# A change to a kernel

A Trainium2 kernel in raw Bass. Each change is traced through the code before it is run; then its result is given, and at the end why.

## The inputs

From the reference program:

~~~python
kernel_name = 'mk_adaln_attn_ffn_d1_seqx_r4_e64c4a'
~~~

The reference program's inputs, by name, type and shape:

~~~text
x: float32 [4, 512, 512]
fside_BxSxS_0: float32 [4, 512, 512]
cond_512: float32 [4, 128]
L0_cond_w: float32 [512]
L0_cond_u: float32 [512]
L0_attn_W_in: float32 [512, 512]
L0_attn_b_in: float32 [512]
L0_attn_W_decay: float32 [512, 512]
L0_attn_b_decay: float32 [512]
L0_attn_W_gate: float32 [512, 512]
L0_attn_b_gate: float32 [512]
L0_attn_W_out: float32 [512, 512]
L0_attn_b_out: float32 [512]
L0_attn_decay_bias: float32 [512]
L0_cond2_w: float32 [512]
L0_cond2_u: float32 [512]
L0_ffn_Wg: float32 [512, 8]
L0_ffn_w1: float32 [8, 512, 2048]
L0_ffn_w2: float32 [8, 2048, 512]
~~~

## The kernel

This version passes the check below. Parts that the changes do not touch are left out, as marked.

~~~python
from contextlib import ExitStack
import math
import concourse.bass as bass
from concourse import mybir
F32 = mybir.dt.float32
F32R = mybir.dt.float32r
BF16 = mybir.dt.bfloat16
I32 = mybir.dt.int32
U32 = mybir.dt.uint32
ALU = mybir.AluOpType
ACT = mybir.ActivationFunctionType
AX = mybir.AxisListType
P = 128
B, T, C = 4, 512, 512
CT = C // P
TT = T // P
NE, DFF, TOPK = 8, 2048, 2
CAP = math.ceil(1.25 * B * T * TOPK / NE)
ST = CAP // P
ROW = C + NE + 1
NO_TOKEN = 1 << 20
CAPV, DEN_MIN = 30.0, 1e-8
FT = DFF // P
FC = 4
NC = FT // FC
PIECES = 2 * FC
W1C, W2C, U1C, U2C, BIN, BGATE, BOUT, BDEC, DBIAS = range(9)
GATE_TILES = [(0, e) for e in range(CT)] + [(m, e) for e in range(CT) for m in (1, 2)]
IN_PSUM = 2
Z_COPIES = len(GATE_TILES) - IN_PSUM
def first_batch(b):
    return isinstance(b, int) and b == 0
def at_least(b, n):
    return not isinstance(b, int) or b >= n
class Steps:
    def __init__(self, eng, sem, base):
        self.eng, self.sem, self.base, self.n = eng, sem, base, 0
    def mark(self, ins):
        ins.then_inc(self.sem, 1)
        self.n += 1
    def wait(self):
        self.eng.wait_ge(self.sem, self.base + self.n)
    def do(self, ins):
        self.mark(ins)
        self.wait()
def build_program(nc, x, fside, cond, w1c, u1c, W_in, b_in, W_decay, b_decay, W_gate, b_gate,
                  W_out, b_out, decay_bias, w2c, u2c, Wg, w1, w2, out):
    slots = nc.dram_tensor("slots", ((NE + 1) * CAP, ROW), F32, kind="Internal").ap()
    out_rows = out.rearrange("b t c -> (b t) c")
    with ExitStack() as ctx:
        def sb(name, shape, dt=F32):
            return ctx.enter_context(nc.sbuf_tensor(name, shape, dt))
# ... lines 53 to 55 left out
        with ExitStack() as early:
            cond_buffers = [early.enter_context(nc.sbuf_tensor(name, [P, 4, T], F32))
                            for name in ("scaled", "k_and_exp_k", "euk", "eukv", "sums_even", "sums_odd")]
        with ExitStack() as early:
            gate_parts = [early.enter_context(nc.sbuf_tensor(name, [P, CT, C], F32R)) for name in (
# ... lines 61 to 63 left out
        load_sems = [ctx.enter_context(nc.semaphore(name)) for name in (
# ... lines 65 to 73 left out
def load_chunk(sp, sems, raw1, raw2, w1, w2, e, c):
    hidden = slice(c * FC * P, (c + 1) * FC * P)
    sp.dma_start(raw1, w1[bass.ds(e, 1), :, hidden].rearrange("o (t p) f -> p (o t) f", p=P)).then_inc(sems[c % 2], 16)
    sp.dma_start(raw2, w2[bass.ds(e, 1), hidden, :].rearrange("o (t p) n -> p (o t) n", p=P)).then_inc(sems[c % 2], 16)
def load_slot_rows(sp, sem, rows, slots, e):
    sp.dma_start(rows[:], slots[bass.ds(e * CAP, CAP)].rearrange("(i p) c -> p i c", p=P)).then_inc(sem, 16)
def pieces(place):
    raw1, raw2, w1h, w1l, w2h, w2l = place
    return ([(raw1[:, n], w1h[:, n], w1l[:, n]) for n in range(CT)] +
            [(raw2[:, n], w2h[:, n], w2l[:, n]) for n in range(FC)])
def weight_high(nc, piece, s_wh):
    raw, high, _ = piece
    nc.scalar.activation(high, raw, ACT.Copy).then_inc(s_wh, 1)
def weight_low(nc, piece, s_wl):
    raw, high, low = piece
    nc.vector.tensor_tensor(low, raw, high.bitcast(F32), ALU.subtract).then_inc(s_wl, 1)
def conditioning_and_routing(nc, ctx, ident, counts, rows, cond_buffers, gate_parts, place0, load_sems,
# ... lines 91 to 93 left out
    def sb(name, shape, dt=F32):
        return ctx.enter_context(nc.sbuf_tensor(name, shape, dt))
    def ps(name, shape, dt=F32):
        return ctx.enter_context(nc.psum_tensor(name, shape, dt))
    def sem(name):
        return ctx.enter_context(nc.semaphore(name))
# ... lines 100 to 103 left out
    token_no = sb("token_no", [P, B * TT], U32)
    vec = sb("vec", [P, 9, CT])
    wm = sb("wm", [P, 4, CT, C])
    wg = sb("wg", [P, CT, NE])
# ... lines 108 to 117 left out
    xT = sb("xT", [P, 2, CT, T])
    kT = cond_buffers[1][:, 0:2]
    ek = cond_buffers[1][:, 2:4]
    ekv = sb("ekv", [P, 2, T])
    euk, eukv = (cond_buffers[n][:].rearrange("p (r c) t -> p r c t", r=2) for n in (2, 3))
    sums = [cond_buffers[n][:].rearrange("p (c n) t -> p c n t", c=2) for n in (4, 5)]
    scaled = cond_buffers[0][:].rearrange("p (c n) t -> p c n t", c=2)
# ... lines 125 to 146 left out
    dest = sb("dest", [P, 2, TT], U32)
    ps_f = ps("ps_f", [P, T])
    ps_x = ps("ps_x", [P, T])
    ps_mm = ps("ps_mm", [P, 3, T])
    bank = lambda e: ps_x[:] if e == 1 else ps_mm[:, (0, None, 1, 2)[e], :]
    ps_to = ps("ps_to", [P, C])
    row_bank = lambda i, banks: (ps_to, ps_x)[i % banks]
    ps_small = ps("ps_small", [P, 512])
    ps_logit = ps_small[:, 0:32].rearrange("p (i e) -> p i e", i=TT)
    ps_pos = ps_small[:, 32:64].rearrange("p (i e) -> p i e", i=TT)
    ps_count = ps_small[:, 64:72]
    ps_decay = ps("ps_decay", [P, 512])[:, 0:B * 2 * CT]
    s_vec, s_w, s_f_in, s_x_in = sem("vec_in"), sem("w_in"), sem("f_in"), sem("x_in")
    s_init, s_x2_out, s_x2_free, s_disp = sem("slots_init"), sem("x2_out"), sem("x2_rows_free"), sem("dispatched")
    s_pool_setup, s_template, s_consts = sem("pool_setup"), sem("template"), sem("consts_ready")
    s_setup_v, s_setup_a = sem("setup_dve"), sem("setup_act")
    s_f_tp, s_x_tp, s_k, s_xT = sem("f_transposed"), sem("x_transposed"), sem("k_ready"), sem("xT_ready")
    s_caps, s_ek, s_euk, s_ekv, s_eukv = sem("caps_ready"), sem("ek_ready"), sem("euk_ready"), sem("ekv_ready"), sem("eukv_ready")
    s_bwd, s_scaled, s_den, s_ln, s_rec, s_newton, s_ratio = (
        sem("bwd_done"), sem("scaled_ready"), sem("den_ready"), sem("ln_ready"), sem("recip_ready"),
        sem("newton_ready"), sem("ratio_ready"))
    s_own = sem("numerator_own_term")
    s_gh, s_gl = sem("gate_operands_high"), sem("gate_operands_low")
    s_fold, s_vt = sem("fold_steps"), sem("vectors_transposed")
    s_sig1, s_r1, s_mm, s_z, s_gates = sem("sig1_ready"), sem("r1_ready"), sem("mm_done"), sem("z_ready"), sem("gates_ready")
    s_rec_steps, s_y, s_wo, s_x2, s_sig2, s_r2 = (
        sem("recurrence_steps"), sem("y_ready"), sem("wout_done"), sem("x2_ready"), sem("sig2_ready"), sem("r2_ready"))
    s_to, s_ev_x2, s_ev_r2, s_logit = sem("rows_transposed"), sem("x2_rows_ready"), sem("r2_rows_ready"), sem("logits_done")
    s_route, s_shift, s_pexp, s_sel, s_pos, s_dest, s_count = (
        sem("route_steps"), sem("shift_ready"), sem("prob_exp"), sem("sel_ready"), sem("pos_done"), sem("dest_ready"), sem("count_done"))
    N_V = 9
    N_VEC = N_V + 1
    ROUTE_STEPS = 17 + 2 * TT
    vec_cond = z_gate[:, 0, :]
    vec_rows = z_gate[0:N_V * CT, 1, 0:P]
    block = ctx.enter_context(nc.Block())
    def gate_piece(n):
        which, dt = divmod(n, CT)
        high, low = gate_parts[2 * which:2 * which + 2]
        raw = r1T[:, (B - 1) % 2, dt, :] if which == 0 else wm[:, which, dt, :]
        return raw, high[:, dt], low[:, dt]
    def col(b, c, ct):
        return bass.ds(b * (2 * CT) + (c * CT + ct), 1)
    @block.sync
    def _(sp):
        def load_f(b):
            sp.dma_start(f_rows[:], fside[bass.ds(b, 1)].rearrange("o (i p) c -> p (o i) c", p=P)).then_inc(s_f_in, 16)
        def load_x(b):
            sp.dma_start(x_rows, x[bass.ds(b, 1)].rearrange("o (i p) c -> p (o i) c", p=P)).then_inc(s_x_in, 16)
        def store(b):
            sp.wait_ge(s_ev_x2, TT * (b + 1))
            sp.dma_start(out_rows[bass.ds(b * T, T)].rearrange("(i p) c -> p i c", p=P), x2_rows[:]).then_inc(s_x2_out, 16)
            sp.wait_ge(s_x2_out, 16 * (b + 1))
            sp.sem_inc(s_x2_free, 1)
        def load_w(n):
            sp.dma_start(wm[:, n], (W_in, W_decay, W_gate, W_out)[n].rearrange("(t p) n -> p t n", p=P)).then_inc(s_w, 16)
        def clear_slots(first, last):
            for e in range(first, last):
                sp.dma_start(slots[e * CAP:(e + 1) * CAP, :].rearrange("(p i) c -> p i c", i=ST),
                             r2_rows[:, 0:1, :].to_broadcast([P, ST, ROW])).then_inc(s_init, 16)
        sp.sem_inc(s_x2_free, 1)
        sp.dma_start(vec_cond[:], cond.rearrange("b d -> (b d)").partition_broadcast(P)).then_inc(s_vec, 16)
        for n, vector in ((W1C, w1c), (W2C, w2c), (U1C, u1c), (U2C, u2c), (BIN, b_in), (BGATE, b_gate),
                          (BOUT, b_out), (BDEC, b_decay), (DBIAS, decay_bias)):
            sp.dma_start(vec_rows[n * CT:(n + 1) * CT, :], vector.rearrange("(t p) -> t p", p=P)).then_inc(s_vec, 16)
        load_f(0)
        load_x(0)
        load_w(0)
        load_w(1)
        sp.wait_ge(s_f_tp, CT)
        load_f(1)
        load_w(2)
        load_w(3)
        sp.dma_start(wg[:], Wg.rearrange("(t p) e -> p t e", p=P)).then_inc(s_w, 16)
        sp.wait_ge(s_x_tp, CT)
        load_x(1)
        sp.wait_ge(s_template, 2)
        clear_slots(1, NE // 2)
        for b in range(2, B):
            sp.wait_ge(s_f_tp, b * CT)
            load_f(b)
            sp.wait_ge(s_x_tp, b * CT)
            load_x(b)
            if b == 2:
                clear_slots(NE // 2, NE + 1)
        store(0)
        sp.wait_ge(s_f_tp, B * CT)
        load_f(B - 1)
        with sp.Fori(1, B - 1) as b:
            store(b)
        sp.wait_ge(s_mm, len(GATE_TILES) * B)
        load_chunk(sp, load_sems, place0[0][:], place0[1][:], w1, w2, 0, 0)
        store(B - 1)
        sp.wait_ge(s_x_tp, B * CT)
        sp.wait_ge(s_disp, 16 * (1 + TT * TOPK * B))
        for i in range(ST):
            sp.dma_start(rows[:, i], slots[i * P:(i + 1) * P]).then_inc(load_sems[5 + i] if i < ST - 1 else load_sems[2], 16)
        sp.wait_ge(s_f_in, 16 * (B + 1))
        sp.wait_ge(s_x2_out, 16 * B)
        sp.wait_ge(s_init, 16 * NE)
    @block.gpsimd
    def _(pool):
        g = nc.gpsimd
        setup = Steps(pool, s_pool_setup, 0)
        setup.mark(g.memset(ident[:], 0.0))
        setup.mark(g.memset(lower[:], 1.0))
        setup.do(g.memset(ones[:], 1.0))
        setup.mark(g.affine_select(out=ident[:], in_=ident[:], compare_op=ALU.not_equal, fill=1.0, base=0,
                                   pattern=[[-1, P]], channel_multiplier=1))
        setup.mark(g.affine_select(out=lower[:], in_=lower[:], compare_op=ALU.is_gt, fill=0.0, base=0,
                                   pattern=[[1, P]], channel_multiplier=-1))
        setup.mark(g.iota(expert_no[:], [[0, TT], [1, NE]], base=0, channel_multiplier=0,
                          allow_small_or_imprecise_dtypes=True))
        setup.mark(g.iota(slot_base[:], [[0, TT], [CAP, NE]], base=0, channel_multiplier=0,
                          allow_small_or_imprecise_dtypes=True))
        setup.mark(g.iota(token_no[:], [[P, B * TT]], base=0, channel_multiplier=1))
        g.memset(carry[:], 0.0).then_inc(s_consts, 1)
        def products(u, ct):
            r = ct % 2
            pool.wait_ge(s_ek, u + 1)
            if not isinstance(u, int) or u >= 2:
                pool.wait_ge(s_den, u - 1)
            g.tensor_tensor(ekv[:, r], ek[:, r], kT[:, r], ALU.mult).then_inc(s_ekv, 1)
            pool.wait_ge(s_euk, u + 1)
            g.tensor_tensor(eukv[:, r, 0], euk[:, r, 0], kT[:, r], ALU.mult)
            g.tensor_tensor(eukv[:, r, 1], euk[:, r, 1], kT[:, r], ALU.mult).then_inc(s_eukv, 1)
        def newton(u, ct):
            r = ct % 2
            pool.wait_ge(s_den, u + 1)
            pool.wait_ge(s_eukv, u + 1)
            for c in range(2):
                g.tensor_tensor(sums[r][:, c, 0], sums[r][:, c, 0], eukv[:, r, c], ALU.add).then_inc(s_own, 1)
                pool.wait_ge(s_rec, 2 * u + c + 1)
                pool.wait_ge(s_own, 2 * u + c + 1)
                g.tensor_tensor(sums[r][:, c, 1], sums[r][:, c, 1], recip0[:, c], ALU.mult)
                g.tensor_tensor(sums[r][:, c, 0], sums[r][:, c, 0], recip0[:, c], ALU.mult).then_inc(s_newton, 1)
        def conditioning(b):
            for s in range(CT + 1):
                if s >= 1:
                    newton(b * CT + (s - 1), s - 1)
                if s < CT:
                    products(b * CT + (s + 1), (s + 1) % CT)
        def dispatch(b):
            pool.wait_ge(s_dest, b + 1)
            pool.wait_ge(s_init, 16 * NE)
            pool.wait_ge(s_disp, 16 * (1 + TT * TOPK * b))
            for i in range(TT):
                pool.wait_ge(s_ev_r2, TT * b + i + 1)
                pool.nop(nofuse=True)
                for k in range(TOPK):
                    pool.indirect_dma_start(
                        out=slots, out_offset=bass.IndirectOffsetOnAxis(ap=dest[:, k, i:i + 1], axis=0),
                        in_=r2_rows[:, i, :], in_offset=None, bounds_check=NE * CAP - 1, oob_is_err=False,
                    ).then_inc(s_disp, 16)
        products(0, 0)
        pool.wait_ge(s_template, 2)
        pool.dma_start(slots[0:CAP, :].rearrange("(p i) c -> p i c", i=ST),
                       r2_rows[:, 0:1, :].to_broadcast([P, ST, ROW])).then_inc(s_disp, 16)
        conditioning(0)
        conditioning(1)
        with pool.Fori(2, B) as b:
            conditioning(b)
            dispatch(b - 2)
        dispatch(B - 2)
        dispatch(B - 1)
        pool.wait_ge(s_disp, 16 * (1 + TT * TOPK * B))
    @block.tensor
    def _(pe):
        def transpose_f(b, ct):
            u = b * CT + ct
            if ct == 0:
                pe.wait_ge(s_f_in, 16 * (b + 1))
            if not (isinstance(u, int) and u == 0):
                pe.wait_ge(s_k, u)
            for i in range(TT):
                last = nc.tensor.transpose(ps_f[:, i * P:(i + 1) * P], f_rows[:, i, ct * P:(ct + 1) * P], ident[:])
            last.then_inc(s_f_tp, 1)
        def transpose_x(b, ct):
            if ct == 0:
                pe.wait_ge(s_x_in, 16 * (b + 1))
                if at_least(b, 2):
                    pe.wait_ge(s_ev_x2, TT * (b - 1))
            if not (first_batch(b) and ct == 0):
                pe.wait_ge(s_xT, b * CT + ct)
            for i in range(TT):
                last = nc.tensor.transpose(ps_x[:, i * P:(i + 1) * P], x_rows[:, i, ct * P:(ct + 1) * P], ident[:])
            last.then_inc(s_x_tp, 1)
        def gate(b, k):
            m, e = GATE_TILES[k]
            if k == 0:
                pe.wait_ge(s_r1, b + 1)
            if k < 3 and at_least(b, 1):
                pe.wait_ge(s_x2, CT * (b - 1) + (1, 3, 4)[k])
            if k >= 3:
                pe.wait_ge(s_z, Z_COPIES * b + k - 2)
            if isinstance(b, int) and b == B - 1 and k >= CT:
                pe.wait_ge(s_gl, 3 * CT)
                high, low = gate_parts[2 * m], gate_parts[2 * m + 1]
                column = slice(e * P, (e + 1) * P)
                for dt in range(CT):
                    nc.tensor.matmul(ps_mm[:, k % 3, :], high[:, dt, column], gate_parts[0][:, dt], start=(dt == 0), stop=False)
                    nc.tensor.matmul(ps_mm[:, k % 3, :], high[:, dt, column], gate_parts[1][:, dt], start=False, stop=False)
                    last = nc.tensor.matmul(ps_mm[:, k % 3, :], low[:, dt, column], gate_parts[0][:, dt], start=False, stop=(dt == CT - 1))
                last.then_inc(s_mm, 1)
                return
            for dt in range(CT):
                last = nc.tensor.matmul(ps_mm[:, k % 3, :], wm[:, m, dt, e * P:(e + 1) * P],
                                        r1T[:, bass.ds(b % 2, 1), dt, :].rearrange("p o t -> p (o t)"),
                                        start=(dt == 0), stop=(dt == CT - 1))
            last.then_inc(s_mm, 1)
        def project(b, x_done):
            for dt in range(CT):
                pe.wait_ge(s_y, CT * b + dt + 1)
                for e in range(CT):
                    if dt == 0 and e == 1:
                        pe.wait_ge(s_xT, CT * x_done)
                    if dt == 0 and e == 2:
                        pe.wait_ge(s_gates, CT * (b + 1))
                    last = nc.tensor.matmul(bank(e), wm[:, 3, dt, e * P:(e + 1) * P], z_gate[:, dt, :],
                                            start=(dt == 0), stop=(dt == CT - 1))
                    if dt == CT - 1:
                        last.then_inc(s_wo, 1)
        def x2_row(b, i):
            if i < 2:
                pe.wait_ge(s_x2, CT * (b + 1))
            else:
                pe.wait_ge(s_ev_x2, TT * b + i - 1)
            for ct in range(CT):
                last = nc.tensor.transpose(row_bank(i, 2)[:, ct * P:(ct + 1) * P], z_dec[:, ct, i * P:(i + 1) * P], ident[:])
            last.then_inc(s_to, 1)
        def r2_row(b, i, banks):
            if i < banks:
                pe.wait_ge(s_r2, b + 1)
                pe.wait_ge(s_ev_x2, TT * (b + 1))
            else:
                pe.wait_ge(s_ev_r2, TT * b + i + 1 - banks)
            for ct in range(CT):
                last = nc.tensor.transpose(row_bank(i, banks)[:, ct * P:(ct + 1) * P], sig[:, ct, i * P:(i + 1) * P], ident[:])
            last.then_inc(s_to, 1)
        def logits(b):
            pe.wait_ge(s_r2, b + 1)
            for i in range(TT):
                for ct in range(CT):
                    last = nc.tensor.matmul(ps_logit[:, i, :], sig[:, ct, i * P:(i + 1) * P], wg[:, ct, :],
                                            start=(ct == 0), stop=(ct == CT - 1))
            last.then_inc(s_logit, 1)
        def places(b):
            pe.wait_ge(s_sel, b + 1)
            for i in range(TT):
                nc.tensor.matmul(ps_pos[:, i, :], lower[:], sel[:, i, :], start=True, stop=False)
                for j in range(i):
                    nc.tensor.matmul(ps_pos[:, i, :], ones[:], sel[:, j, :], start=False, stop=False)
                last = nc.tensor.matmul(ps_pos[:, i, :], ones[:], carry[:], start=False, stop=True)
            last.then_inc(s_pos, 1)
        def step(b, cond, gates, tail):
            banks = 1 if gates else 2
            if cond:
                transpose_f(b, 1)
            if tail:
                project(b - 2, b if cond else B)
            if cond:
                transpose_f(b, 2)
            for k in range(len(GATE_TILES)):
                if gates:
                    gate(b - 1, k)
                if tail and k < TT:
                    x2_row(b - 2, k)
                if tail and k == 5:
                    logits(b - 2)
                if tail and 5 <= k <= 8:
                    r2_row(b - 2, k - 5, banks)
                if cond and k == 2:
                    transpose_f(b, 3)
                if cond and k == 5:
                    transpose_f(b + 1, 0)
                if cond and 6 <= k <= 9:
                    transpose_x(b, k - 6)
                if tail and k == (9 if gates else 6):
                    places(b - 2)
        pe.wait_ge(s_pool_setup, 8)
        pe.wait_ge(s_vec, 16 * N_VEC)
        nc.tensor.transpose(ps_small[:, 0:N_V * CT], vec_rows, ident[0:N_V * CT, 0:N_V * CT]).then_inc(s_vt, 1)
        transpose_f(0, 0)
        step(0, True, False, False)
        pe.wait_ge(s_consts, 2)
        pe.wait_ge(s_w, 16 * 5)
        step(1, True, True, False)
        with pe.Fori(2, B) as b:
            step(b, True, True, True)
        step(B, False, True, True)
        step(B + 1, False, False, True)
        pe.wait_ge(s_dest, B)
        nc.tensor.matmul(ps_count, ones[:], carry[:], start=True, stop=True).then_inc(s_count, 1)
    @block.scalar
    def _(act):
        a = nc.scalar
        def copy_f(b, ct):
            u = b * CT + ct
            act.wait_ge(s_f_tp, u + 1)
            if at_least(u, 2):
                act.wait_ge(s_eukv, u - 1)
            a.activation(kT[:, ct % 2], ps_f[:], ACT.Copy).then_inc(s_k, 1)
        def copy_x(b, ct):
            act.wait_ge(s_x_tp, b * CT + ct + 1)
            if ct == 0 and at_least(b, 2):
                act.wait_ge(s_x2, CT * (b - 1))
            act.nop(nofuse=True)
            a.activation(xT[:, bass.ds(b % 2, 1), ct, :], ps_x[:].rearrange("p (o t) -> p o t", o=1),
                         ACT.Copy).then_inc(s_xT, 1)
        def exps(b, ct):
            u, r = b * CT + ct, ct % 2
            act.wait_ge(s_caps, u + 1)
            a.activation(ek[:, r], ek[:, r], ACT.Exp).then_inc(s_ek, 1)
            a.activation(euk[:, r], euk[:, r], ACT.Exp).then_inc(s_euk, 1)
        def scale(b, ct):
            u, r = b * CT + ct, ct % 2
            if at_least(u, 1):
                act.wait_ge(s_den, u)
            for c in range(2):
                act.wait_ge(s_bwd, 2 * u + c + 1)
                a.activation(scaled[:, c, :, 1:T], sums[r][:, c, :, 1:T], ACT.Copy,
                             scale=one_md2[:, col(b, c, ct)]).then_inc(s_scaled, 1)
        def first_reciprocal(b, ct):
            u, r = b * CT + ct, ct % 2
            act.wait_ge(s_den, u + 1)
            if not isinstance(b, int) or u >= 1:
                act.wait_ge(s_newton, 2 * u)
            for c in range(2):
                a.activation(recip0[:, c], sums[r][:, c, 1], ACT.Ln).then_inc(s_ln, 1)
            for c in range(2):
                act.wait_ge(s_ln, 2 * u + c + 1)
                a.activation(recip0[:, c], recip0[:, c], ACT.Exp, scale=-1.0).then_inc(s_rec, 1)
        def gate_source(k):
            m, e = GATE_TILES[k]
            return (z_in, z_dec, z_gate)[m], (vec[:, BIN, e:e + 1], bdec[:, e:e + 1], vec[:, BGATE, e:e + 1])[m], e
        def gate_sum(b, k):
            if k == 0 and at_least(b, 1):
                act.wait_ge(s_wo, CT * b)
            if k == CT and at_least(b, 1):
                act.wait_ge(s_to, 2 * TT * (b - 1) + TT)
                act.wait_ge(s_sig2, b)
            z, bias, e = gate_source(k)
            act.wait_ge(s_mm, 12 * b + k + 1)
            a.activation(z[:, e], ps_mm[:, k % 3, :], ACT.Identity, bias=bias).then_inc(s_z, 1)
        def inputs(b):
            act.wait_ge(s_z, Z_COPIES * b + CT)
            a.activation(z_in[:], z_in[:], ACT.Silu)
        def gate_functions(b):
            act.wait_ge(s_z, Z_COPIES * (b + 1))
            for k in range(CT, len(GATE_TILES)):
                z, bias, e = gate_source(k)
                if k < Z_COPIES:
                    last = a.activation(z[:, e], z[:, e], ACT.Sigmoid)
                else:
                    act.wait_ge(s_mm, 12 * b + k + 1)
                    last = a.activation(z[:, e], ps_mm[:, k % 3, :], ACT.Sigmoid, bias=bias)
                if GATE_TILES[k][0] == 2:
                    last.then_inc(s_gates, 1)
        def sigmoid_x(b):
            act.wait_ge(s_xT, CT * (b + 1))
            if at_least(b, 1):
                act.wait_ge(s_r1, b)
            if at_least(b, 2):
                act.wait_ge(s_to, 2 * TT * (b - 1))
            act.nop(nofuse=True)
            a.activation(sig[:], xT[:, bass.ds(b % 2, 1)].rearrange("p o c t -> p (o c) t"), ACT.Sigmoid).then_inc(s_sig1, 1)
        def sigmoid_x2(b, r1_done):
            act.wait_ge(s_x2, CT * (b + 1))
            act.wait_ge(s_r1, r1_done)
            a.activation(sig[:], z_dec[:], ACT.Sigmoid).then_inc(s_sig2, 1)
        def x2_row(b, i):
            if i == 0:
                act.wait_ge(s_x2_free, b + 1)
            act.wait_ge(s_to, 2 * TT * b + i + 1)
            a.activation(x2_rows[:, i], row_bank(i, 2)[:], ACT.Copy).then_inc(s_ev_x2, 1)
        def r2_row(b, i, banks):
            if i == 0:
                act.wait_ge(s_init, 16 * NE)
                act.wait_ge(s_disp, 16 * (1 + TT * TOPK * b))
            act.wait_ge(s_to, 2 * TT * b + TT + i + 1)
            a.activation(r2_rows[:, i, 0:C], row_bank(i, banks)[:], ACT.Copy).then_inc(s_ev_r2, 1)
        def probabilities(b):
            act.wait_ge(s_shift, b + 1)
            a.activation(pe_[:], pe_[:], ACT.Exp).then_inc(s_pexp, 1)
        def step(b, cond, gates, tail):
            banks = 1 if gates else 2
            def sums_of(ks):
                if gates:
                    for k in ks:
                        gate_sum(b - 1, k)
            def unit(s):
                if cond:
                    copy_f(b if s + 1 < CT else b + 1, (s + 1) % CT)
                    if s >= 1:
                        first_reciprocal(b, s - 1)
                    scale(b, s)
                    exps(b if s + 1 < CT else b + 1, (s + 1) % CT)
            if cond:
                act.preload_act_table_set("natural_log_exp_and_others")
            if gates and not cond:
                act.wait_ge(s_ratio, 2 * B * CT)
                act.wait_ge(s_eukv, B * CT + 1)
                act.wait_ge(s_w, 16 * 5)
                act.wait_ge(s_r1, B)
                for n in range(3 * CT):
                    raw, high, _ = gate_piece(n)
                    a.activation(high, raw, ACT.Copy).then_inc(s_gh, 1)
            unit(0)
            sums_of([0])
            if tail and gates:
                x2_row(b - 2, 0)
            unit(1)
            sums_of([1])
            if tail and gates:
                x2_row(b - 2, 1)
            if tail:
                sigmoid_x2(b - 2, b if cond else B)
                act.preload_act_table_set("natural_log_exp_and_others")
            if tail and not gates:
                x2_row(b - 2, 0)
                x2_row(b - 2, 1)
            sums_of([2])
            if tail:
                x2_row(b - 2, 2)
            unit(2)
            for k in (3, 4, 5, 6):
                sums_of([k])
                if tail and k == 3:
                    x2_row(b - 2, k)
                if tail and k >= 5:
                    r2_row(b - 2, k - 5, banks)
            if cond:
                copy_x(b, 0)
            unit(3)
            for k in (7, 8):
                sums_of([k])
                if tail:
                    r2_row(b - 2, k - 5, banks)
                if cond:
                    copy_x(b, k - 6)
            if tail:
                probabilities(b - 2)
            if cond:
                first_reciprocal(b, CT - 1)
            if gates:
                inputs(b - 1)
            sums_of([9])
            if cond:
                copy_x(b, CT - 1)
            if gates:
                gate_functions(b - 1)
            if cond:
                sigmoid_x(b)
        act.wait_ge(s_setup_v, 1)
        setup = Steps(act, s_setup_a, 0)
        setup.do(a.activation(ew[:], vec[:, W1C:W2C + 1, :], ACT.Exp))
        setup.do(a.activation(ew[:], ew[:], ACT.Exp, scale=-1.0))
        act.wait_ge(s_setup_v, 2)
        setup.do(a.activation(tf[:], tf[:], ACT.Sigmoid))
        act.preload_act_table_set("natural_log_exp_and_others")
        copy_f(0, 0)
        exps(0, 0)
        act.wait_ge(s_consts, 2)
        step(0, True, False, False)
        step(1, True, True, False)
        with act.Fori(2, B) as b:
            step(b, True, True, True)
        step(B, False, True, True)
        step(B + 1, False, False, True)
        act.wait_ge(load_sems[0], 32)
        for piece in pieces(place0):
            weight_high(nc, piece, load_sems[3])
    @block.vector
    def _(dve):
        v = nc.vector
        d0 = lambda b, c, ct, n: ps_decay[:, col(b, c, ct)].to_broadcast([P, n])
        def caps(b, ct):
            u, r = b * CT + ct, ct % 2
            dve.wait_ge(s_k, u + 1)
            if at_least(u, 2):
                dve.wait_ge(s_den, u - 1)
            v.tensor_scalar(ek[:, r], kT[:, r], CAPV, None, ALU.min)
            for c in range(2):
                last = v.tensor_scalar(euk[:, r, c], kT[:, r], vec[:, U1C + c, ct:ct + 1], CAPV, ALU.add, ALU.min)
            last.then_inc(s_caps, 1)
        setup = Steps(dve, s_setup_v, 0)
        dve.wait_ge(s_vt, 1)
        setup.do(v.tensor_copy(vec[:].rearrange("p n t -> p (n t)"), ps_small[:, 0:N_V * CT]))
        dve.wait_ge(s_vec, 16 * N_VEC)
        setup.mark(v.tensor_reduce(tf[:], vec_cond.rearrange("p (b d) -> p b d", b=B), AX.X, ALU.add))
        setup.mark(v.tensor_tensor(bdec[:], vec[:, BDEC], vec[:, DBIAS], ALU.add))
        dve.wait_ge(s_setup_a, 3)
        setup.mark(v.tensor_scalar(half_tf[:], tf[:], 0.5, 0.5, ALU.mult, ALU.add))
        setup.mark(v.tensor_scalar(neg_scale[:], tf[:], 0.2, 0.8, ALU.mult, ALU.add))
        setup.wait()
        setup.mark(v.tensor_scalar(neg_scale[:], neg_scale[:], -1.0, None, ALU.mult))
        for b in range(B):
            setup.mark(v.tensor_scalar(decay[:, b * 2 * CT:(b + 1) * 2 * CT], ew[:].rearrange("p c t -> p (c t)"),
                                       half_tf[:, b:b + 1], None, ALU.mult))
        caps(0, 0)
        setup.wait()
        setup.mark(v.tensor_copy(ps_decay, decay[:]))
        setup.mark(v.tensor_scalar(one_m[:], decay[:], -1.0, 1.0, ALU.mult, ALU.add))
        setup.wait()
        v.scalar_tensor_tensor(out=one_md2[:], in0=decay[:], scalar=1.0, in1=one_m[:], op0=ALU.add,
                               op1=ALU.mult).then_inc(s_consts, 1)
        v.memset(r2_rows[:, 0], 0.0).then_inc(s_template, 1)
        dve.wait_ge(s_template, 1)
        v.memset(r2_rows[:, 0, C + NE:ROW].bitcast(U32), NO_TOKEN).then_inc(s_template, 1)
        def backward(b, ct):
            u, r = b * CT + ct, ct % 2
            dve.wait_ge(s_ekv, u + 1)
            if at_least(u, 2):
                dve.wait_ge(s_ratio, 2 * (u - 1))
            for c in range(2):
                v.tensor_tensor_scan(sums[r][:, c, 1, ::-1], d0(b, c, ct, T), ek[:, r, ::-1], 0.0, ALU.mult, ALU.add)
                v.tensor_tensor_scan(sums[r][:, c, 0, ::-1], d0(b, c, ct, T), ekv[:, r, ::-1], 0.0, ALU.mult, ALU.add).then_inc(s_bwd, 1)
        def fold(b, ct):
            u, r = b * CT + ct, ct % 2
            steps = Steps(dve, s_fold, 4 * u)
            for c in range(2):
                dve.wait_ge(s_scaled, 2 * u + c + 1)
                for n in range(2):
                    s = sums[r][:, c, n]
                    ins = v.tensor_tensor_scan(s[:, 1:T], d0(b, c, ct, T - 1), scaled[:, c, n, 1:T], s[:, 0:1], ALU.mult, ALU.add)
                    if n == 1:
                        steps.mark(ins)
            steps.wait()
            steps.mark(v.tensor_tensor(sums[r][:, 0, 1], sums[r][:, 0, 1], euk[:, r, 0], ALU.add))
            steps.mark(v.tensor_tensor(sums[r][:, 1, 1], sums[r][:, 1, 1], euk[:, r, 1], ALU.add))
            steps.wait()
            v.tensor_scalar(sums[r][:, :, 1], sums[r][:, :, 1], DEN_MIN, None, ALU.max).then_inc(s_den, 1)
        def ratio(b, ct, c):
            u, r = b * CT + ct, ct % 2
            dve.wait_ge(s_newton, 2 * u + c + 1)
            if ct == 0 and at_least(b, 2):
                dve.wait_ge(*((s_mm, 12 * (b - 1)) if c == 0 else (s_r2, b - 1)))
            v.scalar_tensor_tensor(out=(r1T, ratio2)[c][:, bass.ds(b % 2, 1), ct, :],
                                   in0=sums[r][:, c, 1].rearrange("p (o t) -> p o t", o=1), scalar=2.0,
                                   in1=sums[r][:, c, 0].rearrange("p (o t) -> p o t", o=1),
                                   op0=ALU.subtract, op1=ALU.mult).then_inc(s_ratio, 1)
        def first_out(b):
            dve.wait_ge(s_sig1, b + 1)
            dve.wait_ge(s_ratio, 2 * CT * (b + 1) - 1)
            r1 = r1T[:, bass.ds(b % 2, 1)].rearrange("p o c t -> p (o c) t")
            v.scalar_tensor_tensor(out=r1, in0=r1, scalar=neg_scale[:, bass.ds(b, 1)], in1=sig[:],
                                   op0=ALU.mult, op1=ALU.mult).then_inc(s_r1, 1)
        def recurrence(b):
            steps = Steps(dve, s_rec_steps, 2 * CT * b)
            for e in range(CT):
                dve.wait_ge(s_gates, CT * b + e + 1)
                steps.do(v.scalar_tensor_tensor(out=z_in[:, e], in0=z_dec[:, e], scalar=1.0, in1=z_in[:, e],
                                                op0=ALU.subtract, op1=ALU.mult))
                steps.do(v.tensor_tensor_scan(z_in[:, e], z_dec[:, e], z_in[:, e], 0.0, ALU.mult, ALU.subtract))
                v.tensor_tensor(z_gate[:, e], z_gate[:, e], z_in[:, e], ALU.mult).then_inc(s_y, 1)
        def residual(b):
            for e in range(CT):
                dve.wait_ge(s_wo, CT * b + e + 1)
                if e == 0:
                    dve.wait_ge(s_y, CT * (b + 1))
                v.scalar_tensor_tensor(out=z_dec[:, e:e + 1], in0=bank(e).rearrange("p (o t) -> p o t", o=1), scalar=vec[:, BOUT, e:e + 1],
                                       in1=xT[:, bass.ds(b % 2, 1), e, :], op0=ALU.add, op1=ALU.add).then_inc(s_x2, 1)
        def second_out(b):
            dve.wait_ge(s_sig2, b + 1)
            v.scalar_tensor_tensor(out=sig[:], in0=ratio2[:, bass.ds(b % 2, 1)].rearrange("p o c t -> p (o c) t"),
                                   scalar=neg_scale[:, bass.ds(b, 1)], in1=sig[:],
                                   op0=ALU.mult, op1=ALU.mult).then_inc(s_r2, 1)
        bc = lambda ap: ap.to_broadcast([P, TT, NE])
        def select(b, st):
            dve.wait_ge(s_logit, b + 1)
            st.do(v.tensor_copy(logit[:], ps_logit))
            dve.nop(nofuse=True)
            for i in range(TT):
                st.mark(v.max(top[:, i], logit[:, i]))
            st.wait()
            v.tensor_tensor(pe_[:], logit[:], bc(top[:, :, 0:1]), ALU.subtract).then_inc(s_shift, 1)
            for i in range(TT):
                st.mark(v.max_index(top_i[:, i], top[:, i], logit[:, i]))
            st.wait()
            st.do(v.tensor_copy(top_f[:], top_i[:]))
            for k in range(TOPK):
                st.mark(v.tensor_tensor(oh[:, k], expert_no[:], bc(top_f[:, :, k:k + 1]), ALU.is_equal))
            st.wait()
            v.tensor_tensor(sel[:], oh[:, 0], oh[:, 1], ALU.add).then_inc(s_sel, 1)
            dve.wait_ge(s_sel, b + 1)
            st.mark(v.tensor_reduce(sel_sum[:], sel[:].rearrange("p i e -> p e i"), AX.X, ALU.add))
        def place(b, st):
            dve.wait_ge(s_init, 16 * NE)
            dve.wait_ge(s_disp, 16 * (1 + TT * TOPK * b))
            st.mark(v.tensor_copy(r2_rows[:, :, C + NE:ROW].bitcast(U32),
                                  token_no[:, bass.ds(b * TT, TT)].rearrange("p (i o) -> p i o", o=1)))
            dve.wait_ge(s_pexp, b + 1)
            st.do(v.tensor_reduce(psum_[:], pe_[:], AX.X, ALU.add))
            st.do(v.reciprocal(psum_[:], psum_[:]))
            st.mark(v.tensor_tensor(r2_rows[:, :, C:C + NE], pe_[:], bc(psum_[:].rearrange("p (i o) -> p i o", o=1)), ALU.mult))
            dve.wait_ge(s_pos, b + 1)
            st.do(v.tensor_scalar(slot_t[:], ps_pos, float(CAP), float(NO_TOKEN), ALU.is_ge, ALU.mult))
            st.do(v.tensor_tensor(slot_f[:], ps_pos, slot_t[:], ALU.add))
            st.do(v.tensor_tensor(slot_f[:], slot_f[:], slot_base[:], ALU.add))
            for k in range(TOPK):
                st.do(v.tensor_tensor(slot_t[:], slot_f[:], oh[:, k], ALU.mult))
                st.do(v.tensor_reduce(dest_f[:, k], slot_t[:], AX.X, ALU.add))
            st.do(v.tensor_tensor(carry[:], carry[:], sel_sum[:], ALU.add))
            dve.wait_ge(s_disp, 16 * (1 + TT * TOPK * b))
            v.tensor_copy(dest[:], dest_f[:]).then_inc(s_dest, 1)
            assert st.n == ROUTE_STEPS, st.n
        dve.wait_ge(s_consts, 2)
        dve.wait_ge(s_pool_setup, 8)
        def step(b, cond, gates, tail):
            st = Steps(dve, s_route, ROUTE_STEPS * (b - 2)) if tail else None
            def gate_operands():
                for n in range(3 * CT):
                    raw, high, low = gate_piece(n)
                    dve.wait_ge(s_gh, n + 1)
                    v.tensor_tensor(low, raw, high.bitcast(F32), ALU.subtract).then_inc(s_gl, 1)
            for s in range(CT):
                if cond:
                    backward(b, s)
                if tail and s == 0:
                    residual(b - 2)
                    if gates and not cond:
                        gate_operands()
                if cond:
                    caps(b if s + 1 < CT else b + 1, (s + 1) % CT)
                    fold(b, s)
                if tail and s == 1:
                    second_out(b - 2)
                if tail and s == 2:
                    select(b - 2, st)
                if cond and s >= 1:
                    ratio(b, s - 1, 0)
                    ratio(b, s - 1, 1)
            if cond:
                ratio(b, CT - 1, 0)
            if gates:
                recurrence(b - 1)
            if cond:
                first_out(b)
                ratio(b, CT - 1, 1)
            if tail:
                place(b - 2, st)
        step(0, True, False, False)
        step(1, True, True, False)
        with dve.Fori(2, B) as b:
            step(b, True, True, True)
        step(B, False, True, True)
        step(B + 1, False, False, True)
        dve.wait_ge(s_count, 1)
        v.tensor_copy(counts[:], ps_count).then_inc(s_count, 1)
# ... lines 796 to 799 left out
def experts(nc, ctx, ident, counts, rows, place0, load_sems, slots, out_rows, w1, w2):
    def sb(name, shape, dt=F32):
        return ctx.enter_context(nc.sbuf_tensor(name, shape, dt))
    def ps(name, shape, dt=F32):
        return ctx.enter_context(nc.psum_tensor(name, shape, dt))
    def sem(name):
        return ctx.enter_context(nc.semaphore(name))
# ... lines 807 to 824 left out
    SPLIT_AT = {0: range(0, 0), 1: range(0, 3), 2: range(3, 7), 3: range(7, 8)}
    TURN_AT = {3: 0, 5: 1, 7: 2, 9: 3, 11: 4}
    HALF = P // 2
    CLASSES = range(4 * HALF, CAP + 1, HALF)
    def by_class(eng, e, body):
        count = eng.value_load(counts[0:1, bass.ds(e, 1)], min_val=0, max_val=B * T)
        def choose(classes):
            if len(classes) == 1:
                body(classes[0])
                return
            middle = (len(classes) - 1) // 2
            with eng.If(count < classes[middle] + 1):
                choose(classes[:middle + 1])
            with eng.Else():
                choose(classes[middle + 1:])
        choose(CLASSES)
    def slot_tiles(n):
        return [(i, min(P, n - i * P)) for i in range(-(-n // P))]
    def hidden_parts(f, n):
        return ((0, 0, n // 2, 1), (1, n // 2, n, 1)) if n > 512 else ((f % 2, 0, n, 2),)
    def turned(e, i):
        return ps_y[:, i, :].rearrange("p (t q) -> p t q", q=P) if isinstance(e, int) else ps_t[:]
# ... lines 847 to 849 left out
        def weights(e, c):
            load_chunk(sp, s_w, raw1[c % 2][:], raw2[c % 2][:], w1, w2, e, c)
        def expert(e):
            for c in range(NC):
                if not (isinstance(e, int) and c < 2):
                    sp.wait_ge(s_wl, PIECES * (e * NC + (c - 1)))
                if not (isinstance(e, int) and c == 0):
                    weights(e, c)
                if c == 1:
                    sp.wait_ge(s_tp, ST * (e + 1))
                    sp.wait_ge(s_gate, e + 1)
                    sp.wait_ge(s_token, e + 1)
                    load_slot_rows(sp, s_rows, rows, slots, e + 1)
# ... lines 863 to 871 left out
    def _(pool):
        nc.gpsimd.memset(y[:], 0.0).then_inc(s_y0, 1)
        def expert(e, first):
# ... lines 875 to 887 left out
            for i in range(ST):
                pool.indirect_dma_start(
                    out=out_rows, out_offset=bass.IndirectOffsetOnAxis(ap=token[:, i:i + 1], axis=0),
                    in_=y[:, i, :], in_offset=None, bounds_check=B * T - 1, oob_is_err=False,
                    compute_op=ALU.add).then_inc(s_add, 16)
        expert(0, True)
        with pool.Fori(1, NE) as e:
# ... lines 895 to 898 left out
        def turn(e, i):
            if isinstance(e, int) and i < ST - 1:
                pe.wait_ge(s_first_rows[i], 16)
            else:
                pe.wait_ge(s_rows, 16 * (e + 1))
            if not isinstance(e, int):
                pe.wait_ge(s_xl, ST * e + i)
            for ct in range(CT):
                last = nc.tensor.transpose(turned(e, i)[:, ct, :], rows[:, i, ct * P:(ct + 1) * P], ident[:])
            last.then_inc(s_tp, 1)
# ... lines 909 to 928 left out
        def down(e, f, n):
            if f == 0:
                pe.wait_ge(s_ya, e + 1)
                pe.wait_ge(s_yv, e + 1)
            pe.wait_ge(s_hl, 2 * (e * FT + f) + 4)
            r, j = (f // FC) % 2, f % FC
            for i, m in slot_tiles(n):
                tok = slice(i * P, i * P + m)
                nc.tensor.matmul(ps_y[0:m, i, :], hh[:, f % 2, tok], w2h[r][:, j], start=(f == 0), stop=False)
                nc.tensor.matmul(ps_y[0:m, i, :], hl[:, f % 2, tok], w2h[r][:, j], start=False, stop=False)
                last = nc.tensor.matmul(ps_y[0:m, i, :], hh[:, f % 2, tok], w2l[r][:, j], start=False, stop=(f == FT - 1))
            last.then_inc(s_y if f == FT - 1 else s_f, 1)
# ... lines 941 to 945 left out
                def body(n):
                    up(e, par, 0, n)
                    for f in range(FT):
                        if f + 1 < FT:
                            up(e, par, f + 1, n)
                        if f in TURN_AT:
                            turn(e + 1, TURN_AT[f])
                        down(e, f, n)
# ... lines 954 to 957 left out
        def token_high(e, par, i):
            act.wait_ge(s_tp, ST * e + i + 1)
            a.activation(xh[:, par, :, i * P:(i + 1) * P], turned(e, i), ACT.Copy).then_inc(s_xh, 1)
# ... lines 961 to 992 left out
    def _(dve):
        v = nc.vector
        def token_low(e, par, i):
            dve.wait_ge(s_xh, ST * e + i + 1)
            s = slice(i * P, (i + 1) * P)
            v.tensor_tensor(xl[:, par, :, s], turned(e, i), xh[:, par, :, s].bitcast(F32), ALU.subtract).then_inc(s_xl, 1)
# ... lines 999 to 1004 left out
        with dve.Fori(0, NE // 2) as pair:
            for par in range(2):
# ... lines 1007 to 1011 left out
                def body(n):
# ... lines 1013 to 1028 left out
                    for i, m in slot_tiles(n)[1::2]:
                        last = v.tensor_scalar(y[0:m, i], ps_y[0:m, i, :], gate[0:m, i:i + 1], None, ALU.mult)
                    last.then_inc(s_yv, 1)
                by_class(dve, e, body)
_INS = ["x", "fside_BxSxS_0", "cond_512", "L0_cond_w", "L0_cond_u", "L0_attn_W_in", "L0_attn_b_in",
        "L0_attn_W_decay", "L0_attn_b_decay", "L0_attn_W_gate", "L0_attn_b_gate", "L0_attn_W_out",
        "L0_attn_b_out", "L0_attn_decay_bias", "L0_cond2_w", "L0_cond2_u", "L0_ffn_Wg", "L0_ffn_w1", "L0_ffn_w2"]
def kernel(**inputs):
# ... lines 1037 to 1042 left out
    for name in _INS:
        a = _np.ascontiguousarray(inputs[name])
        arrays[f"in_{name}_dram"] = a
        args.append(nc.dram_tensor(f"in_{name}_dram", a.shape, _mybir.dt.from_np(a.dtype), kind="ExternalInput").ap())
    args.append(nc.dram_tensor("out_0_dram", (B, T, C), _mybir.dt.float32, kind="ExternalOutput").ap())
# ... lines 1048 to 1051 left out
~~~

## The check

Each version is built for the chip and then run in the instruction-level simulator with its race detector on. The run must end, and the outputs must be finite and agree with the reference within bounds. A version can fail by a data race, a semaphore race, a deadlock, NaN or inf, wrong values, a read of memory that it has not written, or a refusal by the build. The simulator fills memory that was never written with NaN and refuses most reads of bytes that still belong to an earlier tile. The race detector takes semaphore waits and drains, with what follows from them, as order. Queue order serves between TensorE's matmuls and transposes, except in the row-tile case below; on another engine it does not order a compute instruction's write after an earlier compute instruction's read, whatever the distance. It also counts as data races, when nothing orders them, two engines on one PSUM bank and 32-partition quadrant, reads included; two matmuls from different row tiles of one tiling mode into one bank and quadrant; and two Pool instructions in which different Q7 cores both read or both write the same 16 partitions, the cores being counted from each operand's start partition. A wait on an engine's compute instruction covers its earlier compute instructions. Most reads of SBUF or PSUM bytes last written under another tensor's name are refused, padding included.

## Change 1, to the kernel above

~~~diff
--- before.py
+++ after.py
@@ -318,6 +318,7 @@
                 pe.wait_ge(s_f_in, 16 * (b + 1))
             if not (isinstance(u, int) and u == 0):
                 pe.wait_ge(s_k, u)
+                pe.wait_ge(s_caps, u)
             for i in range(TT):
                 last = nc.tensor.transpose(ps_f[:, i * P:(i + 1) * P], f_rows[:, i, ct * P:(ct + 1) * P], ident[:])
             last.then_inc(s_f_tp, 1)
@@ -622,12 +623,13 @@
         d0 = lambda b, c, ct, n: ps_decay[:, col(b, c, ct)].to_broadcast([P, n])
         def caps(b, ct):
             u, r = b * CT + ct, ct % 2
-            dve.wait_ge(s_k, u + 1)
+            dve.wait_ge(s_f_tp, u + 1)
             if at_least(u, 2):
                 dve.wait_ge(s_den, u - 1)
-            v.tensor_scalar(ek[:, r], kT[:, r], CAPV, None, ALU.min)
+                dve.wait_ge(s_eukv, u - 1)
+            v.tensor_scalar(ek[:, r], ps_f[:], CAPV, None, ALU.min)
             for c in range(2):
-                last = v.tensor_scalar(euk[:, r, c], kT[:, r], vec[:, U1C + c, ct:ct + 1], CAPV, ALU.add, ALU.min)
+                last = v.tensor_scalar(euk[:, r, c], ps_f[:], vec[:, U1C + c, ct:ct + 1], CAPV, ALU.add, ALU.min)
             last.then_inc(s_caps, 1)
         setup = Steps(dve, s_setup_v, 0)
         dve.wait_ge(s_vt, 1)
~~~

### Trace

1. The diff, in order.
 - Hunk 1, PE `transpose_f`: adds `pe.wait_ge(s_caps, u)` beside `pe.wait_ge(s_k, u)` for every u except a static 0. The bank is `ps_f`.
 - Hunk 2, DVE `caps`: the wait `s_k, u + 1` becomes `s_f_tp, u + 1`; `s_eukv, u - 1` is added for u >= 2; three `tensor_scalar` inputs move from `kT[:, r]` (SBUF) to `ps_f[:]` (PSUM). The outputs `ek[:, r]` and `euk[:, r, c]` and the increment of `s_caps` stay.

2. Does the new PE wait deadlock? `transpose_f` for u=1 needs `s_caps` 1, from `caps(0, 0)` in the DVE setup, whose own wait is only for transpose 0. For u=2 it needs `caps` of u=1. DVE issues that after `backward(0, 0)`, which waits on `s_ekv` 1; Pool's `products(0, 0)` needs `s_ek` 1, which ACT's `exps(0, 0)` gives after `s_caps` 1. No cycle appears.
 - Middle trip b=2: `transpose_f(b, 2)` needs `caps` of u=9, after `residual(0)`, which needs `project(0)`; PE issues `project` before that transpose.
 - `transpose_f(b + 1, 0)` at k=5 needs `caps` of u=11, after `second_out(0)`. That waits on `s_sig2`, which ACT issues after `unit(1)` and `sums_of([1])`; PE has done those gates, and its `x2_row` calls, before k=5.
 - Last: at b=3 the call uses u=16 and needs `caps` of u=15, issued at s=2 in the same way. The chain closes.

3. Does DVE's new wait stall? `s_eukv, u - 1` is the wait `copy_f` already makes before writing `kT`. For u=2 it asks for 1, from `products` of u=0, which precedes everything that needs `caps(2)`. No stall.

4. Are the operands legal? `ps_f` is `[P, T]` fp32, 2 KiB, one bank. Each `tensor_scalar` has one PSUM tensor input; `vec[:, U1C + c, ct:ct + 1]` is an SBUF pointer scalar. VectorE may read PSUM. Legal.

5. Are the old values of `ek` and `euk` safe to overwrite? For u=2, `s_den` 1 covers DVE's fold of u=0, and `s_eukv` 1 covers Pool's products of u=0, including the earlier `ekv` read of `ek`. Closed by the two waits.

6. Can PE overwrite `ps_f` while either reader is still at work? Transpose u now waits for `s_k` u (ACT done with u-1) and for `s_caps` u; that increment sits on the last of three DVE reads, and a wait on an engine's compute instruction covers its earlier compute instructions. Closed by the pair of waits.

7. Are the two readers of `ps_f` ordered against each other? ACT: `act.wait_ge(s_f_tp, u + 1)`, then `a.activation(kT[:, ct % 2], ps_f[:], ACT.Copy).then_inc(s_k, 1)`. DVE: `dve.wait_ge(s_f_tp, u + 1)`, then three reads of `ps_f[:]`. Both cover 128 partitions, so all four quadrants of one bank.
 - In the old code `s_k, u + 1` put DVE after ACT, and DVE read SBUF. That wait is gone.
 - At u=0: ACT's `copy_f(0, 0)` comes after its three setup activations and waits on `s_f_tp` 1. DVE passed `s_setup_a` 3, which covers only ACT's work before the copy, then waits on `s_f_tp` 1. `copy_f(0, 0)` waits on nothing from `caps(0, 0)`. ACT waits on `s_caps` only in `exps(0, 0)`, after the copy was issued; DVE does not wait on `s_k` at all.
 - At u=1: `copy_f(0, 1)` follows `exps(0, 0)`, which orders it after `caps(0, 0)` only. DVE's `caps(0, 1)` follows `backward(0, 0)`, whose `s_ekv` 1 chain reaches ACT's `exps(0, 0)`, before `copy_f(0, 1)`. Again unordered.
 - At u=9, likewise: `s_den` and `s_eukv` 8 concern units 0 to 7, not this unit's copy.
 Finding: ACT and DVE both read one PSUM bank and quadrant with nothing ordering them. The Trainium skill's PSUM page says that a ScalarE read against a VectorE read on one bank and quadrant raises `PSUM_COLLISION`; the check counts reads as well.

8. Weighing. Liveness, operand legality, overwriting of `ps_f` and reuse of `ek`/`euk` all close. The unordered pair of reads exists on every schedule from unit 0 on, since it rests on missing order and not on timing. The forecast is a data race on the `ps_f` bank between `copy_f` and `caps`, met at the first unit.

Verdict before the run: it fails with a data race (chance of passing: 3 in 100).

### Result

The version failed with a data race.

~~~text
PsumBankConflict: PSUM bank conflict (core 0): Activation READ(ps_f) and the earlier DVE READ(ps_f) both use PSUM bank 0, partitions 0-31, and nothing orders them: the earlier instruction is DVE instruction #13 and engine Activation is only synchronized with DVE instructions through #2.
Prior Instruction I-2021 : DVE TensorScalarPtr out=[dt.float32@euk_set+512:[[2048, 128], [1, 512]]] in=[dt.float32@ps_f_set:[[512, 128], [1, 512]], dt.float32@vec_set+12:[[36, 128], [1, 1]], 30] op0=AluOpType.add reverse0=False op1=AluOpType.min reverse1=False apply_transpose=False is_tensor_scalar_addr=False is_scalar_tensor_tensor=False is_tensor_tensor_scan=False negate_second_output=False  update:S[caps_ready]++1
Current Instruction I-1331 : ACT Activation wait:S[f_transposed]>=1 out=[dt.float32@k_and_exp_k_set:[[2048, 128], [1, 512]]] in=[dt.float32@ps_f_set:[[512, 128], [1, 512]], 0, 1, 0] func=ActivationFunctionType.Copy  update:S[k_ready]++1
~~~

## Why change 1 failed

Another version passed the same check. Against the failing version:

~~~diff
--- before.py
+++ after.py
@@ -623,10 +623,9 @@
         d0 = lambda b, c, ct, n: ps_decay[:, col(b, c, ct)].to_broadcast([P, n])
         def caps(b, ct):
             u, r = b * CT + ct, ct % 2
-            dve.wait_ge(s_f_tp, u + 1)
+            dve.wait_ge(s_k, u + 1)
             if at_least(u, 2):
                 dve.wait_ge(s_den, u - 1)
-                dve.wait_ge(s_eukv, u - 1)
             v.tensor_scalar(ek[:, r], ps_f[:], CAPV, None, ALU.min)
             for c in range(2):
                 last = v.tensor_scalar(euk[:, r, c], ps_f[:], vec[:, U1C + c, ct:ct + 1], CAPV, ALU.add, ALU.min)
~~~

The change moves the input of `caps` from `kT[:, r]` to `ps_f[:]` and replaces `dve.wait_ge(s_k, u + 1)` with `dve.wait_ge(s_f_tp, u + 1)`. ACT's `copy_f` reads the same `ps_f` after waiting on `s_f_tp` and, from u = 2 on, `s_eukv`; neither wait covers this unit's `caps`. Both readers are thus released by one transpose, and nothing orders one after the other.

The message shows it at the first unit: ACT waits for `S[f_transposed]>=1`, while the DVE read is instruction #13 and ACT is synchronized with DVE only through #2. The named DVE read is the second `euk` one, since it carries `update:S[caps_ready]++1`. The rule comes from the stated check, which counts two engines' reads on one bank and 32-partition quadrant; the PSUM page of the Trainium skill agrees.

The repair restores `dve.wait_ge(s_k, u + 1)`. `s_k` is incremented by the ACT copy itself, so DVE reads only once that copy is complete: a cure. Dropping the `s_eukv` wait is not part of it. ACT waits on `s_eukv, u - 1` before the copy, so `s_k` carries that order.

A run on the chip could go wrong: the skill page measured overlapping ScalarE and VectorE reads raising `PSUM_COLLISION`, with wrong data mostly returned. Whether the reads overlap in this kernel is not run.

The trace in hindsight. The forecast was right, and step 7 decided it: both engines wait on the same `s_f_tp` value and then read `ps_f`, with no wait from one to the other. The message names that pair at unit 0. The passing version keeps the added `s_caps` wait in `transpose_f` and the PSUM inputs, so the doubts of steps 2, 4 and 6 are settled for the check. Step 5 leaned on the direct `s_eukv` wait; the passing version gets that order through `s_k`. In step 2, the `transpose_f(b + 1, 0)` call at b=2 is u=12 and needs `s_caps` 12, given by `caps` of u=11, as written.

To carry over. When a reader moves from an SBUF copy to the PSUM source of that copy, check that it still waits for the copying engine: two engines' reads of one bank and quadrant need an order, and a shared wait on the producer gives none.
